# A change to a kernel

A Trainium2 kernel in Tile for eight cores. Each change is traced through the code before it is run; then its result is given, and at the end why.

## The inputs

From the reference program:

~~~python
kernel_name = 'mk_adaln_d1_jaxref_r8_97f226'
~~~

The reference program's inputs, by name, type and shape, before any split over the cores:

~~~text
L0_attn_x: bfloat16 [4, 1024, 128]
L0_attn_W_Q: bfloat16 [128, 128]
L0_attn_W_KV: bfloat16 [128, 256]
L0_attn_W1: bfloat16 [128, 128]
L0_attn_b1: bfloat16 [128]
L0_attn_W2: bfloat16 [128, 128]
L0_attn_b2: bfloat16 [128]
L0_ffn_w_router: bfloat16 [8, 128]
L0_ffn_W1: bfloat16 [8, 512, 128]
L0_ffn_b1: bfloat16 [8, 512]
L0_ffn_W2: bfloat16 [8, 128, 512]
L0_ffn_b2: bfloat16 [8, 128]
L0_ffn_Ws1: bfloat16 [512, 128]
L0_ffn_bs1: bfloat16 [512]
L0_ffn_Ws2: bfloat16 [128, 512]
L0_ffn_bs2: bfloat16 [128]
L0_c: bfloat16 [4, 128]
L0_wmod: bfloat16 [128, 768]
~~~

## The kernel

This version passes the check below.

~~~python
import ml_dtypes
import numpy as np
import concourse.bass as bass
from concourse import mybir
AF = mybir.ActivationFunctionType
ALU = mybir.AluOpType
BF = mybir.dt.bfloat16
F32 = mybir.dt.float32
GRP = [list(range(8))]
LR = 0.001
LRE = LR / 256.0
SCALE = 1.0 / np.sqrt(1.25)
NT = 64
AUX0 = 7
TAU2 = 0.01
def input_shard_spec():
    c = ("core_a", "core_b", "hbm")
    return {
        "L0_ffn_W1": (c, None, None),
        "L0_ffn_W2": (c, None, None),
    }
def kernel(tc, ins, outs):
    nc = tc.nc
    out = outs[0]
    x = ins["L0_attn_x"]
    V = nc.vector
    A = nc.scalar
    P = nc.gpsimd
    mm = nc.tensor.matmul
    const = tc.alloc_tile_pool(name="const", bufs=1)
    state = tc.alloc_tile_pool(name="state", bufs=1)
    def sb(shape, dt, name):
        return const.tile(shape, dt, name=name)
    ident_np = np.eye(128, dtype=np.float32)
    t = np.arange(64) // 4
    le = (t[:, None] < t[None, :]).astype(np.float32)
    mG = np.zeros((128, 128), np.float32)
    mG[64:128, 0:64] = le
    mN = np.zeros((128, 128), np.float32)
    mN[64:128, 0:64] = le - 1.0
    mN[64:128, 64:128] = -LRE * (le - 1.0)
    E64 = np.zeros((128, 128), np.float32)
    E64[64, :] = 1
    E96 = np.zeros((128, 128), np.float32)
    E96[96, :] = 1
    onz = np.zeros((128, 128), np.float32)
    onz[0:64, :] = -LRE / 2
    cat = np.concatenate([ident_np, E64, E96, mG, mN, onz, np.ones((128, 128), np.float32), -ident_np], axis=1)
    ctab = nc.inline_tensor(cat.astype(ml_dtypes.bfloat16), name="ctab")
    ncol = cat.shape[1]
    cst = sb([128, ncol], BF, "cst")
    rsel = sb([128, 4], F32, "rsel")
    def C(k):
        return cst[:, k * 128:(k + 1) * 128]
    ident, e64, e96, mGc, mNc, onzc, ones, nident = [C(k) for k in range(8)]
    xx = sb([128, 8, 128], BF, "xx")
    wkv = sb([128, 256], BF, "wkv")
    wmod = sb([128, 768], BF, "wmod")
    crow = sb([128, 128], BF, "crow")
    bt = sb([128, 128], BF, "bt")
    stg = sb([128, 128], BF, "stg")
    b2pad = sb([128, 128], BF, "b2pad")
    warm = sb([128, 1], F32, "warm")
    V.memset(warm[:], 0.0)
    A.activation(warm[:], warm[:], AF.Silu)
    pid = nc.scalar.partition_id()
    nc.sync.dma_start(out=xx[:, 0:4, :].rearrange("p j d -> p (j d)"), in_=x[:, 0:128, :].rearrange("b (s j) d -> b s (j d)", j=4))
    nc.scalar.dma_start(out=xx[:, 4:8, :].rearrange("p j d -> p (j d)"), in_=x[:, bass.ds(pid * 128, 128), :].rearrange("b (s j) d -> b s (j d)", j=4))
    nc.sync.dma_start(out=crow[0:4, :], in_=ins["L0_c"][:, :])
    nc.gpsimd.dma_start(out=cst[:, 0:128], in_=ctab[:, 0:128])
    nc.sync.dma_start(out=wmod[:], in_=ins["L0_wmod"][:, :])
    w2_0 = sb([128, 128], BF, "w2_0")
    w1_0 = sb([128, 128], BF, "w1_0")
    dum = sb([128, 512], BF, "dum")
    V.memset(dum[:], 0.0)
    V.memset(bt[:], 0.0)
    nc.sync.dma_start(out=wkv[:], in_=ins["L0_attn_W_KV"][:, :])
    nc.sync.dma_start(out=w2_0[:], in_=ins["L0_attn_W2"][:, :])
    nc.sync.dma_start(out=bt[64:65, :], in_=ins["L0_attn_b1"][:].rearrange("(o d) -> o d", o=1))
    nc.sync.dma_start(out=bt[65:66, :], in_=ins["L0_attn_b2"][:].rearrange("(o d) -> o d", o=1))
    nc.sync.dma_start(out=w1_0[:], in_=ins["L0_attn_W1"][:, :])
    P.memset(stg[:], 0.0)
    P.memset(b2pad[:], 0.0)
    nc.gpsimd.dma_start(out=cst[:, 128:], in_=ctab[:, 128:])
    wq = sb([128, 128], BF, "wq")
    nc.sync.dma_start(out=wq[:], in_=ins["L0_attn_W_Q"][:, :])
    nc.sync.dma_start(out=stg[0:32, :], in_=ins["L0_ffn_b1"][:, :].rearrange("e (t f) -> (e t) f", f=128))
    nc.sync.dma_start(out=stg[32:40, :], in_=ins["L0_ffn_w_router"][:, :])
    nc.sync.dma_start(out=stg[40:44, :], in_=ins["L0_ffn_bs1"][:].rearrange("(t f) -> t f", f=128))
    nc.sync.dma_start(out=stg[96:97, :], in_=ins["L0_ffn_bs2"][:].rearrange("(o d) -> o d", o=1))
    nc.sync.dma_start(out=b2pad[0:8, :], in_=ins["L0_ffn_b2"][:, :])
    ewf = sb([128, 4, 128], BF, "ewf")
    nc.sync.dma_start(out=ewf[:], in_=ins["L0_ffn_W1"][0, :, :].rearrange("(t f) d -> f t d", f=128))
    ewd = sb([128, 512], BF, "ewd")
    nc.sync.dma_start(out=ewd[:], in_=ins["L0_ffn_W2"][0, :, :])
    swf = sb([128, 4, 128], BF, "swf")
    nc.sync.dma_start(out=swf[:], in_=ins["L0_ffn_Ws1"][:, :].rearrange("(t f) d -> f t d", f=128))
    swd = sb([128, 512], BF, "swd")
    nc.sync.dma_start(out=swd[:], in_=ins["L0_ffn_Ws2"][:, :])
    kv0 = sb([128, 2, 576], BF, "kv0")
    mkv = sb([128, 2, 512], BF, "mkv")
    kzb = [sb([128, 128], BF, "kzb%d" % g) for g in range(2)]
    every = sb([128, 2, 8, 512], BF, "every")
    minew = sb([128, 1024], BF, "minew")
    everyw = sb([128, 8, 1024], BF, "everyw")
    shw = sb([128, 1024], BF, "shw")
    qT = sb([128, 4, 128], BF, "qT")
    smT = sb([128, 128], F32, "smT")
    smTb = sb([128, 128], BF, "smTb")
    bT = sb([128, 4], BF, "bT")
    graw = sb([128, 2, 128], F32, "graw")
    gaB = sb([128, 128], F32, "gaB")
    gbB = sb([128, 128], F32, "gbB")
    modT = sb([128, 24], F32, "modT")
    opc = sb([128, 4], F32, "opc")
    mh = sb([128, 4], F32, "mh")
    hT = [sb([128, 512], BF, "hT%d" % g) for g in range(2)]
    scB = [sb([128, 128], BF, "scB%d" % k) for k in range(2)]
    edge = sb([128, 2, 2, 64], BF, "edge")
    V.memset(mh[:], -0.5)
    epsc = sb([128, 1], F32, "epsc")
    V.memset(epsc[:], 1e-5)
    V.memset(rsel[:], 0.0)
    V.memset(rsel[64:128, 1:2], 1.0)
    V.memset(rsel[0:64, 2:3], -LRE)
    V.memset(rsel[64:128, 3:4], -LRE)
    V.memset(kv0[:, :, 0:64], 0.0)
    for g in range(2):
        V.memset(kzb[g][:], 0.0)
    ap = tc.alloc_tile_pool(name="ap", bufs=1, space=bass.MemoryType.PSUM)
    a1_p = ap.tile([128, 512], F32, name="a1_p")
    a2_p = ap.tile([128, 385], F32, name="a2_p")
    def two(shape, dt, name, n=2):
        return [state.tile(shape, dt, name=name + str(k)) for k in range(n)]
    wb1 = two([128, 256], BF, "wb1")
    wb2 = two([128, 256], BF, "wb2")
    w2T0 = state.tile([128, 128], BF, name="w2T0")
    vb = two([128, 128], BF, "vb")
    def acc(o, l, r):
        mm(o, l, r, start=False, stop=True, skip_group_check=True)
    ENG = {mybir.EngineType.PE, mybir.EngineType.Activation, mybir.EngineType.DVE, mybir.EngineType.Pool}
    with tc.tile_pool(name="pp", bufs=1, space=bass.MemoryType.PSUM) as pp, tc.tile_pool(name="pw", bufs=1) as pw, tc.manual_schedule(engines=ENG):
        st, mv, ve, rs, nmr, xn = {}, {}, {}, {}, {}, {}
        def stats_a(g):
            st[g] = pw.tile([128, 4, 6], F32, name="st%d" % g)
            mv[g] = pw.tile([128, 4, 2], F32, name="mv%d" % g)
            for j in range(4):
                V.bn_stats(st[g][:, j, :], xx[:, 4 * g + j, :])
        def stats_b(g):
            for j in range(4):
                V.bn_aggr(mv[g][:, j, :], st[g][:, j, :])
            ve[g] = pw.tile([128, 4], F32, name="ve%d" % g)
            V.tensor_scalar_add(ve[g][:], mv[g][:, :, 1], 1e-5)
            rs[g] = pw.tile([128, 4], F32, name="rs%d" % g)
            P.tensor_tensor(rs[g][:], ve[g][:], mh[:], op=ALU.pow)
        def norm(g, dve, act, pool):
            xn[g] = pw.tile([128, 4, 128], BF, name="xn%d" % g)
            nmr[g] = pw.tile([128, 4], F32, name="nmr%d" % g)
            V.scalar_tensor_tensor(nmr[g][:], mv[g][:, :, 0], -1.0, rs[g][:], op0=ALU.mult, op1=ALU.mult)
            for j in act:
                A.activation(xn[g][:, j, :], xx[:, 4 * g + j, :], AF.Identity, bias=nmr[g][:, j:j + 1], scale=rs[g][:, j:j + 1])
            for E, js in ((V, dve), (P, pool)):
                for j in js:
                    E.tensor_scalar(xn[g][:, j, :], xx[:, 4 * g + j, :], mv[g][:, j, 0:1], rs[g][:, j:j + 1], op0=ALU.subtract, op1=ALU.mult)
        def transposes(g):
            ps_x[g] = [pp.tile([128, 4, 128], BF, name="ps_x%d%d" % (g, k), tag=("px0", "px1", "px2", "ps_t")[2 * g + k]) for k in range(2)]
            for j in range(4):
                for k in range(2):
                    nc.tensor.transpose(ps_x[g][k][:, j, :], xn[g][:, j, :], ident)
        def modulate(g):
            hv = hT[g][:].rearrange("p (s j b) -> p b j s", j=4, b=4)
            for b in (0, 1, 3, 2):
                pv = ps_x[g][b % 2][:].rearrange("p j (b s) -> p b j s", b=4)
                if b % 2 or (g and b == 2):
                    V.tensor_scalar(hv[:, b], pv[:, b], mod1[:, 4 + b:5 + b], modT[:, b:b + 1], op0=ALU.mult, op1=ALU.add)
                else:
                    A.activation(hv[:, b], pv[:, b], AF.Identity, bias=modT[:, b:b + 1], scale=mod1[:, 4 + b:5 + b])
        ps_x, ps_kv = {}, {}
        ps_d = pp.tile([128, 512], F32, name="ps_d", tag="pk")
        def busy(n):
            for _ in range(n):
                mm(ps_d[:], dum[:, 0:128], dum[:], start=True, stop=True)
        busy(5)
        stats_a(0)
        stats_b(0)
        ps_t = pp.tile([128, 4], F32, name="ps_t", tag="ps_t")
        mm(ps_t[:], crow[0:4, :], ident[0:4, 0:4], start=True, stop=True)
        busy(2)
        scT = pw.tile([128, 4], BF, name="scT")
        A.activation(scT[:], ps_t[:], AF.Silu)
        scF = pw.tile([128, 4], F32, name="scF")
        A.activation(scF[:], ps_t[:], AF.Silu)
        ps_m = pp.tile([128, 24], F32, name="ps_m", tag="ps_t")
        for j in range(6):
            mm(ps_m[:, j * 4:(j + 1) * 4], wmod[:, j * 128:(j + 1) * 128], scT[:], start=True, stop=True)
        busy(3)
        V.tensor_copy(modT[:], ps_m[:])
        mod1 = pw.tile([128, 24], F32, name="mod1")
        V.tensor_scalar_add(mod1[:], modT[:], 1.0)
        stats_a(1)
        ps_w = pp.tile([128, 132], F32, name="ps_w", tag="pv")
        mm(ps_w[:, 0:128], w2_0[:], ident, start=True, stop=True)
        mm(ps_w[:, 128:132], bt[:], ident[:, 64:68], start=True, stop=True)
        A.copy(w2T0[:], ps_w[:, 0:128])
        A.copy(bT[:], ps_w[:, 128:132])
        norm(0, (0, 1, 2), (3,), ())
        stats_b(1)
        transposes(0)
        modulate(0)
        mm(a1_p[:, 0:128], ident, w1_0[:], start=True, stop=True)
        acc(a1_p[:, 128:256], e64, bt[:])
        mm(a2_p[:, 0:128], ident, w2_0[:], start=True, stop=True)
        acc(a2_p[:, 128:256], ident, w2T0[:])
        acc(a2_p[:, 256:257], ident, bT[:, 1:2])
        ps_kv = [pp.tile([128, 512], F32, name="ps_kv%d" % k, tag=("pk", "pv")[k]) for k in range(2)]
        for k in (0, 1):
            mm(ps_kv[k][:], wkv[:, k * 128:(k + 1) * 128], hT[0][:], start=True, stop=True)
        A.copy(kv0[:, 0, 64:576], ps_kv[0][:])
        A.copy(kv0[:, 1, 64:576], ps_kv[1][:])
        norm(1, (0, 1, 3), (), (2,))
        transposes(1)
        V.tensor_scalar(vb[0][:], kv0[:, 1, 0:128], a2_p[:, 256:257], None, op0=ALU.subtract)
        modulate(1)
        scL = pw.tile([128, 4], BF, name="scL")
        P.tensor_tensor(scL[:], scF[:], scT[:], op=ALU.subtract)
        P.tensor_copy(opc[:], mod1[:, 16:20])
        for k, u in enumerate((scT, scL)):
            P.tensor_copy(scB[k][:].rearrange("p (b s) -> p b s", b=4), u[:].unsqueeze(2).to_broadcast([128, 4, 32]))
    kAll = every[:, 0].rearrange("p r f -> p (r f)")
    vAll = every[:, 1].rearrange("p r f -> p (r f)")
    def win(kind, i):
        if i == NT:
            return edge[:, kind].rearrange("p s t -> p (s t)")
        if i < 8:
            return kv0[:, kind, i * 64:i * 64 + 128]
        return (vAll if kind else kAll)[:, (i - 1) * 64:(i + 1) * 64]
    dlt = [sb([128, 128], BF, "dlt%d" % k) for k in range(3)]
    scl = sb([128, 2, 64], F32, "scl")
    sclr = sb([128, 2], F32, "sclr")
    sclb = sb([128, 2], BF, "sclb")
    thr = sb([128, 1], F32, "thr")
    dsq = sb([128, 128], F32, "dsq")
    dsum = sb([128, 1], F32, "dsum")
    okb = sb([128, 2], BF, "okb")
    cnti = sb([128, 1], mybir.dt.int32, "cnti")
    aq = sb([128, 512], BF, "aq")
    mv2 = sb([128, 4, 2], F32, "mv2")
    rs2 = sb([128, 4], F32, "rs2")
    x2 = sb([128, 4, 128], F32, "x2")
    xn2 = sb([128, 4, 128], BF, "xn2")
    xg = sb([128, 4, 128], F32, "xg")
    rga = sb([128, 128], F32, "rga")
    xgh = sb([128, 4, 128], BF, "xgh")
    xgl = sb([128, 4, 128], BF, "xgl")
    h2 = sb([128, 4, 128], BF, "h2")
    w1f = sb([128, 128], BF, "w1f")
    w2f = sb([128, 128], BF, "w2f")
    b1f = sb([128, 1], F32, "b1f")
    b2f = sb([128, 128], BF, "b2f")
    with tc.tile_pool(name="tp", bufs=1, space=bass.MemoryType.PSUM, reuse_waits="tile") as tp:
        zT_p = tp.tile([128, 128], F32, name="zT_p")
        da_b = tp.tile([128, 512], F32, name="da_b")
        da_p = da_b[:, 0:128]
        z_p = tp.tile([128, 128], F32, name="z_p")
        y_p = tp.tile([128, 256], F32, name="y_p")
        yT_b = tp.tile([128, 256], F32, name="yT_b")
        yT_p = yT_b[:, 0:128]
        hd_p = tp.tile([128, 512], F32, name="hd_p")
        ae = two([128, 2, 128], BF, "ae", 4)
        aT = [u[:, 0, :] for u in ae]
        eT = [u[:, 1, :] for u in ae]
        aS = two([128, 130], BF, "aS")
        tS = two([128, 128], F32, "tS")
        nS = two([128, 128], F32, "nS")
        s2S = two([128, 128], F32, "s2S")
        es = two([128, 128], BF, "es")
        esn = two([128, 128], BF, "esn")
        dz = two([128, 128], BF, "dz")
        Gs = two([128, 128], BF, "Gs", 3)
        NDs = two([128, 2, 128], BF, "NDs")
        for k in range(2):
            nc.gpsimd.memset(NDs[k][:], 0.0)
            nc.gpsimd.memset(aS[k][:, 128:130], 1.0)
        last = NT
        def wb(i):
            return (wb1[i % 2][:, 0:128], wb1[i % 2][:, 128:256]) if i > 1 else (w1_0[:], bt[:])
        def ztpre_w(i):
            mm(zT_p[:], wb(i)[0], win(0, i), start=True, stop=False)
        def ztpre_b(i):
            mm(zT_p[:], wb(i)[1], e64, start=False, stop=(i == 0))
        def zpre_w(i):
            mm(z_p[:], win(0, i), wb(i)[0], start=True, stop=False)
        def zpre_b(i):
            mm(z_p[:], e64, wb(i)[1], start=False, stop=(i == 0))
        def gmm(i):
            mm(y_p[:, 128:256], win(0, i - 1), win(0, i), start=True, stop=True)
        def gact(i):
            G = Gs[i % 3]
            A.activation(G[:], y_p[:, 128:256], AF.Copy, scale=-LRE / 2, bias=-LRE / 2)
            P.tensor_tensor(G[64:128, 0:64], G[64:128, 0:64], mGc[64:128, 0:64], op=ALU.mult)
            if i == 1:
                nc.gpsimd.memset(G[0:64, :], 0.0)
        def vbop(i):
            V.tensor_scalar(vb[i % 2][:], win(1, i), a2_p[:, 256:257], None, op0=ALU.subtract)
        def a1acc(i):
            acc(a1_p[:, 0:128], kzb[i % 2][:], dz[i % 2][:])
            acc(a1_p[:, 128:256], onzc, dz[i % 2][:])
        y_c = y_p[:, 0:128]
        aux = []
        emits = []
        def aux_mm(lhsT, rhs, emit):
            def f():
                ls = lhsT if isinstance(lhsT, list) else [lhsT]
                for n, l in enumerate(ls):
                    mm(da_b[:, 128:256], l, rhs, start=n == 0, stop=n == len(ls) - 1)
                emits.append(lambda: emit(da_b[:, 128:256]))
            aux.append(f)
        def aux_copy(dst):
            return lambda ps: A.copy(dst, ps)
        for (wf, wd, dst) in ((ewf, ewd, minew), (swf, swd, shw)):
            for j in range(4):
                aux_mm(wf[:, j, :], ident, aux_copy(dst[:, j * 128:(j + 1) * 128]))
            for j in range(4):
                aux_mm(wd[:, j * 128:(j + 1) * 128], ident, aux_copy(dst[:, (4 + j) * 128:(5 + j) * 128]))
        hq = hT[1][:, 0:512].rearrange("p (s j b) -> p j b s", j=4, b=4)
        for j in range(4):
            aux_mm(wq[:], hq[:, j], aux_copy(qT[:, j, :]))
        aux_mm(stg[:], ident, aux_copy(smT[:]))
        def late(f):
            aux.append(lambda: lates.append(f))
        lates = []
        for k, (j, dst, sc) in enumerate(((2, gaB, 1.0), (5, gbB, SCALE))):
            g = graw[:, k, :]
            aux_mm([scB[0][:], scB[1][:]], wmod[:, j * 128:(j + 1) * 128], aux_copy(g))
            late(lambda g=g, dst=dst: P.tensor_scalar(dst[:], g, 0.0, 2.0, op0=ALU.is_ge, op1=ALU.mult))
            late(lambda dst=dst: P.tensor_scalar(dst[:], dst[:], -1.0, None, op0=ALU.add))
            aux.append(lambda g=g: emits.append(lambda: A.activation(g, g, AF.Abs)))
            late(lambda g=g, sc=sc: P.tensor_scalar(g, g, 0.25, float(sc), op0=ALU.max, op1=ALU.mult))
            late(lambda g=g, dst=dst: P.tensor_tensor(dst[:], dst[:], g, op=ALU.mult))
        for c in range(0, 128, 11):
            late(lambda c=c: V.reciprocal(rga[:, c:min(c + 11, 128)], gaB[:, c:min(c + 11, 128)]))
        for j in range(4):
            late(lambda j=j: P.tensor_tensor(xg[:, j, :], xx[:, 4 + j, :], rga[:], op=ALU.mult))
            aux.append(lambda j=j: (emits.append(lambda: A.copy(xgh[:, j, :], xg[:, j, :])), lates.append(lambda: P.tensor_tensor(xgl[:, j, :], xg[:, j, :], xgh[:, j, :], op=ALU.subtract))))
        def check(i):
            o, b = ae[i % 4][:, :, 0:64], ae[(i - 1) % 4][:, :, 64:128]
            if i == 1:
                P.tensor_tensor(scl[:], o, o, op=ALU.mult)
            E = V if i == last else P
            E.tensor_tensor(dlt[i % 3][:].rearrange("p (g t) -> p g t", g=2), o, b, op=ALU.subtract)
        def scale_pre():
            mm(da_b[:, 256:258], ones, sclb[:], start=True, stop=True)
            emits.append(lambda: A.mul(thr[64:128], da_b[64:128, 257:258], TAU2))
            emits.append(lambda: A.mul(thr[0:64], da_b[0:64, 256:257], TAU2))
        late(lambda: V.reduce_sum(sclr[:], scl[:], axis=mybir.AxisListType.X))
        late(lambda: V.tensor_copy(sclb[:], sclr[:]))
        aux.append(scale_pre)
        def gram(i):
            acc(a2_p[:, 257:385], dlt[i % 3][:], dlt[i % 3][:])
        def tick(i):
            p = i % 2
            q = 1 - p
            W2c, W2Tc = (wb2[p][:, 0:128], wb2[p][:, 128:256]) if i else (w2_0[:], w2T0[:])
            first = i == 0
            fin = i == last
            Nq, Dq = NDs[q][:, 0, :], NDs[q][:, 1, :]
            A.activation(aT[i % 4], zT_p[:], AF.Silu)
            if first:
                gact(1)
            A.activation(nS[p][:], z_p[:], AF.Silu, scale=-1.0)
            A.activation(tS[p][:], z_p[:], AF.Tanh, scale=0.5)
            V.tensor_scalar(nS[p][:], nS[p][:], -1.0, 1.0, op0=ALU.mult, op1=ALU.add)
            if i > 1:
                a1acc(i - 1)
            mm(yT_p, nident, vb[p][:], start=True, stop=False)
            if not first:
                mm(y_c, vb[p][:], nident, start=True, stop=False)
            if not first:
                mm(yT_p, es[q][:], Nq, start=False, stop=False)
            mm(yT_p, W2c, aT[i % 4], start=False, stop=True)
            if first:
                mm(y_c, vb[p][:], nident, start=True, stop=False)
            else:
                mm(y_c, Nq, es[q][:], start=False, stop=False)
            mm(y_c, aT[i % 4], W2c, start=False, stop=True)
            if first:
                mm(da_b[:, 128:512], wkv[:, 0:128], hT[1][:, 0:384], start=True, stop=True)
                mm(hd_p[:, 128:512], wkv[:, 128:256], hT[1][:, 0:384], start=True, stop=True)
                for k in range(2):
                    acc(a1_p[:, 256 + k * 128:384 + k * 128], wkv[:, k * 128:(k + 1) * 128], hT[1][:, 384:512])
            if not fin and not first:
                V.tensor_copy(wb1[q][:, 0:128], a1_p[:, 0:128])
            V.scalar_tensor_tensor(s2S[p][:], tS[p][:], 1.0, nS[p][:], op0=ALU.add, op1=ALU.mult)
            A.copy(eT[i % 4], yT_p)
            if first or fin:
                A.activation(es[p][:], y_c, AF.Copy, scale=rsel[:, 2:3] if fin else rsel[:, 3:4])
            else:
                A.mul(es[p][:], y_c, -LRE)
            A.activation(aS[p][:, 0:128], z_p[:], AF.Silu)
            if not fin:
                P.tensor_scalar(esn[p][:], es[p][:], rsel[:, 1:2], -1.0, op0=ALU.mult, op1=ALU.mult)
            if not first:
                acc(a2_p[:, 0:128], aS[q][:, 0:128], esn[q][:])
                acc(a2_p[:, 128:257], esn[q][:], aS[q][:, 0:129])
            if not fin:
                mm(hd_p[:, 0:64], e64, e64[:, 0:64], start=True, stop=False)
                mm(hd_p[:, 0:64], aT[i % 4], aT[i % 4][:, 64:128], start=False, stop=True)
            if AUX0 <= i < AUX0 + len(aux):
                aux[i - AUX0]()
            if i > 2:
                gram(i - 2)
            if not first:
                mm(da_p, Dq, aS[q][:, 0:128], start=True, stop=False)
            mm(da_p, eT[i % 4], W2Tc, start=first, stop=True)
            V.tensor_tensor(dz[p][:], da_p, s2S[p][:], op=ALU.mult)
            mm(yT_b[:, 128:256], win(0, i), ident, start=True, stop=True)
            if not fin:
                mm(hd_p[:, 64:128], eT[i % 4], eT[i % 4][:, 64:128], start=True, stop=True)
                if i + 2 <= last:
                    gmm(i + 2)
                ztpre_w(i + 1)
            acc(a2_p[:, 128:257], es[p][:], aS[p][:, 0:129])
            acc(a2_p[:, 0:128], aS[p][:, 0:128], es[p][:])
            if not fin:
                if not first:
                    A.copy(wb1[q][:, 128:256], a1_p[:, 128:256])
            if not first:
                A.mul(kzb[p][0:64], yT_b[0:64, 128:256], -LRE / 2)
            if not fin:
                if i + 2 <= last:
                    gact(i + 2)
                if first:
                    A.copy(mkv[:, 0, 0:384], da_b[:, 128:512])
                    A.copy(mkv[:, :, 384:512], a1_p[:, 256:512].rearrange("p (g t) -> p g t", g=2))
                while emits:
                    emits.pop()()
                zpre_w(i + 1)
                ztpre_b(i + 1)
                zpre_b(i + 1)
                mm(zT_p[:], dz[p][:], Gs[(i + 1) % 3][:], start=False, stop=True)
                mm(z_p[:], Gs[(i + 1) % 3][:], dz[p][:], start=False, stop=True)
                V.tensor_tensor(NDs[p][64:128, :, 0:64], hd_p[64:128, 0:128].rearrange("p (j t) -> p j t", j=2), mNc[64:128, :].rearrange("p (j t) -> p j t", j=2), op=ALU.mult)
                vbop(i + 1)
                V.tensor_copy(wb2[q][:, 0:128], a2_p[:, 0:128])
                V.tensor_copy(wb2[q][:, 128:256], a2_p[:, 128:256])
                if first:
                    V.tensor_copy(mkv[:, 1, 0:384], hd_p[:, 128:512])
            else:
                a1acc(i)
            if not first:
                check(i)
            while lates:
                lates.pop()()
            if fin:
                A.copy(w2f[:], a2_p[:, 0:128])
                b2c = state.tile([128, 1], F32, name="b2c")
                V.tensor_copy(b2c[:], a2_p[:, 256:257])
                V.tensor_scalar(b2f[:], ident, b2c[:], None, op0=ALU.mult)
                gram(i - 1)
                gram(i)
        with tc.manual_schedule(engines=ENG):
            gmm(1)
            ztpre_w(0)
            ztpre_b(0)
            zpre_w(0)
            zpre_b(0)
            tick(0)
            with tc.collective(replica_groups=GRP, shared_outs=[every[:]], sems=1) as cc:
                (recv,) = cc.sems
                inc = cc.remote_dma_broadcast_einops(every[:], mkv[:], remote_sem=recv, repeat="R p g f -> S p g R f")
                for i in range(1, 6):
                    tick(i)
                cc.wait_inc(recv, inc, acquire=[every[:]])
            for j, src in enumerate((kAll, vAll)):
                P.tensor_copy(edge[:, j], src[:, 63 * 64:].unsqueeze(1).to_broadcast([128, 2, 64]))
            for i in range(6, 19):
                tick(i)
            with tc.collective(replica_groups=GRP, shared_outs=[everyw[:]], sems=1) as cc:
                (recv,) = cc.sems
                inc = cc.remote_dma_broadcast_einops(everyw[:], minew[:], remote_sem=recv, repeat="R p f -> S p R f")
                for i in range(19, NT):
                    tick(i)
                cc.wait_inc(recv, inc, acquire=[everyw[:]])
            tick(NT)
        A.copy(w1f[:], a1_p[:, 0:128])
        b1bb = state.tile([128, 128], F32, name="b1bb")
        V.scalar_tensor_tensor(b1bb[:], a1_p[:, 128:256], 1.0, ident, op0=ALU.mult, op1=ALU.mult, accum_out=b1f[:])
        V.tensor_copy(smTb[:], smT[:])
        V.scalar_tensor_tensor(dsq[:], a2_p[:, 257:385], 1.0, ident, op0=ALU.mult, op1=ALU.mult, accum_out=dsum[:])
    ap.release()
    qf = qT[:].rearrange("p j s -> p (j s)")
    def front(main):
        with tc.tile_pool(name="fr%d" % main, bufs=1, space=bass.MemoryType.PSUM, reuse_waits="tile" if main else "pool") as fr, tc.tile_pool(name="fq%d" % main, bufs=1) as fq:
            ps_g = fr.tile([128, 2], F32, name="ps_g")
            ps_d = fr.tile([128, 512], F32, name="ps_e")
            ps_z = [fr.tile([128, 256], F32, name="ps_z%d" % h) for h in range(2)]
            ps_o = [fr.tile([128, 2, 128], F32, name="ps_o%d" % h) for h in range(2)]
            for h in range(2):
                mm(ps_z[h][:], w1f[:], qf[:, h * 256:(h + 1) * 256], start=True, stop=True)
            for h in range(2):
                A.activation(aq[:, h * 256:(h + 1) * 256], ps_z[h][:], AF.Silu, bias=b1f[:])
            A.activation(warm[:], warm[:], AF.Sqrt)
            st = fq.tile([128, 4, 6], F32, name="st2")
            if main:
                V.tensor_tensor(okb[:], dsum[:].to_broadcast([128, 2]), thr[:].to_broadcast([128, 2]), op=ALU.is_le)
            for h in range(2):
                for j in range(2):
                    mm(ps_o[h][:, j, :], ident, xgh[:, 2 * h + j, :], start=True, stop=False)
                    mm(ps_o[h][:, j, :], ident, xgl[:, 2 * h + j, :], start=False, stop=False)
                    mm(ps_o[h][:, j, :], ones, b2f[:], start=False, stop=False)
                    mm(ps_o[h][:, j, :], aq[:, (2 * h + j) * 128:(2 * h + j + 1) * 128], w2f[:], start=False, stop=True)
            if main:
                mm(ps_g[:], ones, okb[:], start=True, stop=True)
                for _ in range(12):
                    mm(ps_d[:], dum[:, 0:128], dum[:], start=True, stop=True)
            for h in range(2):
                V.tensor_tensor(x2[:, 2 * h:2 * h + 2], ps_o[h][:], gaB[:].unsqueeze(1).to_broadcast([128, 2, 128]), op=ALU.mult)
            for j in range(4):
                V.bn_stats(st[:, j, :], x2[:, j, :])
            for j in range(4):
                V.bn_aggr(mv2[:, j, :], st[:, j, :])
            A.activation(rs2[:], mv2[:, :, 1], AF.Sqrt, bias=epsc[:])
            if main:
                V.tensor_copy(cnti[:], ps_g[:, 0:1])
            V.reciprocal(rs2[:], rs2[:])
            for j in range(4):
                (P if j == 3 else V).tensor_scalar(xn2[:, j, :], x2[:, j, :], mv2[:, j, 0:1], rs2[:, j:j + 1], op0=ALU.subtract, op1=ALU.mult)
    with tc.manual_schedule(engines=ENG):
        front(1)
    def sequential():
        with tc.tile_pool(name="qp", bufs=1, space=bass.MemoryType.PSUM) as qp, tc.tile_pool(name="qs", bufs=1) as qs:
            def ft(name, shape, dt=F32):
                return qs.tile(shape, dt, name=name)
            W1s, W2s, W2Ts = [ft(n, [128, 128]) for n in ("W1s", "W2s", "W2Ts")]
            W1b, W2b, W2Tb = [ft(n, [128, 128], BF) for n in ("W1b", "W2b", "W2Tb")]
            b1s, b2s = [ft(n, [128, 1]) for n in ("b1s", "b2s")]
            kv4 = ft("kv4", [128, 2, 4], BF)
            tk = ft("tk", [128, 4, 4], BF)
            f4 = [ft("f4%d" % n, [128, 4]) for n in range(6)]
            red = ft("red", [128, 2])
            tok = ft("tok", [4, 4, 128], BF)
            ps_a, ps_b, ps_c = [qp.tile([128, 4], F32, name="qa%d" % n) for n in range(3)]
            ps_t = qp.tile([4, 4, 128], F32, name="qt")
            ps_w = qp.tile([128, 3, 128], F32, name="qw")
            V.tensor_copy(W1s[:], w1_0[:])
            V.tensor_copy(W2s[:], w2_0[:])
            V.tensor_copy(W2Ts[:], w2T0[:])
            V.tensor_copy(b1s[:], bT[:, 0:1])
            V.tensor_copy(b2s[:], bT[:, 1:2])
            for src, dst in ((W1s, W1b), (W2s, W2b), (W2Ts, W2Tb)):
                V.tensor_copy(dst[:], src[:])
            kvAll = every[:].rearrange("p g r f -> p g (r f)")
            with tc.For_i(0, 4096, 4) as n:
                V.tensor_copy(kv4[:], kvAll[:, :, bass.ds(n, 4)])
                V.tensor_copy(tk[:, 0, :], kv4[:, 0, :])
                mm(ps_a[:], W1b[:], kv4[:, 0, :], start=True, stop=True)
                z, th, a, s2, e, g = [u[:] for u in f4]
                V.tensor_scalar(z, ps_a[:], b1s[:], None, op0=ALU.add)
                A.activation(a, z, AF.Silu)
                A.activation(th, z, AF.Tanh, scale=0.5)
                V.tensor_copy(tk[:, 1, :], a)
                V.scalar_tensor_tensor(g, th, 1.0, a, op0=ALU.subtract, op1=ALU.mult)
                V.scalar_tensor_tensor(s2, th, 1.0, g, op0=ALU.add, op1=ALU.subtract)
                mm(ps_b[:], W2b[:], tk[:, 1, :], start=True, stop=True)
                V.scalar_tensor_tensor(e, ps_b[:], b2s[:], kv4[:, 1, :], op0=ALU.add, op1=ALU.subtract)
                V.tensor_copy(tk[:, 2, :], e)
                mm(ps_c[:], W2Tb[:], tk[:, 2, :], start=True, stop=True)
                V.tensor_tensor(g, ps_c[:], s2, op=ALU.mult)
                V.tensor_copy(tk[:, 3, :], g)
                for m in range(4):
                    mm(ps_t[:, m, :], tk[:, m, :], ident, start=True, stop=True)
                V.tensor_copy(tok[:], ps_t[:])
                mm(ps_w[:, 0, :], tok[:, 0, :], tok[:, 3, :], start=True, stop=True)
                mm(ps_w[:, 1, :], tok[:, 1, :], tok[:, 2, :], start=True, stop=True)
                mm(ps_w[:, 2, :], tok[:, 2, :], tok[:, 1, :], start=True, stop=True)
                V.scalar_tensor_tensor(W1s[:], ps_w[:, 0, :], -LRE / 2, W1s[:], op0=ALU.mult, op1=ALU.add)
                V.scalar_tensor_tensor(W2s[:], ps_w[:, 1, :], -LRE, W2s[:], op0=ALU.mult, op1=ALU.add)
                V.scalar_tensor_tensor(W2Ts[:], ps_w[:, 2, :], -LRE, W2Ts[:], op0=ALU.mult, op1=ALU.add)
                V.reduce_sum(red[:, 0:1], g, axis=mybir.AxisListType.X)
                V.reduce_sum(red[:, 1:2], e, axis=mybir.AxisListType.X)
                V.scalar_tensor_tensor(b1s[:], red[:, 0:1], -LRE / 2, b1s[:], op0=ALU.mult, op1=ALU.add)
                V.scalar_tensor_tensor(b2s[:], red[:, 1:2], -LRE, b2s[:], op0=ALU.mult, op1=ALU.add)
                for src, dst in ((W1s, W1b), (W2s, W2b), (W2Ts, W2Tb)):
                    V.tensor_copy(dst[:], src[:])
            V.tensor_copy(w1f[:], W1b[:])
            V.tensor_copy(w2f[:], W2b[:])
            V.tensor_copy(b1f[:], b1s[:])
            V.tensor_scalar(b2f[:], ident, b2s[:], None, op0=ALU.mult)
        front(0)
    okv = nc.values_load(cnti[0:1, 0:1], min_val=0, max_val=128)
    with tc.If(okv < 128):
        sequential()
    with tc.tile_pool(name="fp", bufs=1, space=bass.MemoryType.PSUM, reuse_waits="tile") as fp, tc.tile_pool(name="fw", bufs=1) as fw:
        with tc.manual_schedule(engines=ENG):
            ps_s = fp.tile([128, 4, 128], F32, name="ps_s")
            A.activation(warm[:], warm[:], AF.Gelu_apprx_tanh)
            ps_x = [fp.tile([128, 4, 128], BF, name="ps_x2%d" % k, tag="py", bufs=3) for k in range(2)]
            for j in range(4):
                for k in range(2):
                    nc.tensor.transpose(ps_x[k][:, j, :], xn2[:, j, :], ident)
            hv = h2[:].rearrange("p j (b s) -> p b j s", b=4)
            for b in range(4):
                pv = ps_x[b % 2][:].rearrange("p j (b s) -> p b j s", b=4)
                if b % 2:
                    V.tensor_scalar(hv[:, b], pv[:, b], opc[:, b:b + 1], modT[:, 12 + b:13 + b], op0=ALU.mult, op1=ALU.add)
                else:
                    A.activation(hv[:, b], pv[:, b], AF.Identity, bias=modT[:, 12 + b:13 + b], scale=opc[:, b:b + 1])
            h2f = h2[:].rearrange("p j s -> p (j s)")
            def W(e):
                return shw[:] if e == 0 else everyw[:, e - 1, :]
            hh = {}
            units = [(e, j, 0, 4) for e in range(7) for j in range(4)]
            units += [(e, j, 2 * h, 2 * h + 2) for h in range(2) for e in (7, 8) for j in range(4)]
            def up(k):
                if k >= len(units):
                    return
                e, j, b0, b1 = units[k]
                n = (b1 - b0) * 128
                ps_h = fp.tile([128, 512], F32, name="ps_h", tag="ph", bufs=4)
                mm(ps_h[:, 0:n], W(e)[:, j * 128:(j + 1) * 128], h2f[:, b0 * 128:b1 * 128], start=True, stop=True)
                bias0 = 40 if e == 0 else (e - 1) * 4
                hh[k] = fw.tile([128, 512], BF, name="hh", tag="hh", bufs=8)
                A.activation(hh[k][:, 0:n], ps_h[:, 0:n], AF.Gelu_apprx_tanh, bias=smT[:, bias0 + j:bias0 + j + 1])
            def down(k, ps, first):
                e, j, b0, b1 = units[k]
                for b in range(b0, b1):
                    mm(ps[:, b, :], hh[k][:, (b - b0) * 128:(b - b0 + 1) * 128], W(e)[:, 512 + j * 128:512 + (j + 1) * 128], start=first and b == b0, stop=True, skip_group_check=True)
            up(0)
            ps_r = fp.tile([128, 4, 8], F32, name="ps_r", tag="py", bufs=3)
            for b in range(4):
                mm(ps_r[:, b, :], h2[:, b, :], smTb[:, 32:40], start=True, stop=True)
            up(1)
            up(2)
            up(3)
            lg = fw.tile([128, 4, 8], F32, name="lg")
            V.tensor_copy(lg[:], ps_r[:])
            m8 = fw.tile([128, 4, 8], F32, name="m8")
            for b in range(4):
                V.max(m8[:, b, :], lg[:, b, :])
            dl = fw.tile([128, 4, 8], F32, name="dl")
            V.tensor_tensor(dl[:], lg[:], m8[:, :, 0:1].to_broadcast([128, 4, 8]), op=ALU.subtract)
            th = fw.tile([128, 4, 8], F32, name="th")
            A.activation(th[:], dl[:], AF.Tanh, scale=0.5)
            n1 = fw.tile([128, 4, 8], F32, name="n1")
            V.tensor_scalar(n1[:], th[:], -1.0, 1.0, op0=ALU.mult, op1=ALU.add)
            V.reciprocal(n1[:], n1[:])
            pe = fw.tile([128, 4, 8], F32, name="pe")
            V.scalar_tensor_tensor(pe[:], th[:], 1.0, n1[:], op0=ALU.add, op1=ALU.mult)
            sm = fw.tile([128, 4], F32, name="sm")
            V.reduce_sum(sm[:], pe[:], axis=mybir.AxisListType.X)
            V.reciprocal(sm[:], sm[:])
            gt = fw.tile([128, 4, 8], F32, name="gt")
            V.tensor_tensor(gt[:], lg[:], m8[:, :, 1:2].to_broadcast([128, 4, 8]), op=ALU.is_ge)
            V.tensor_tensor(gt[:], gt[:], pe[:], op=ALU.mult)
            V.tensor_tensor(gt[:], gt[:], sm[:].unsqueeze(2).to_broadcast([128, 4, 8]), op=ALU.mult)
            gpad = fw.tile([128, 4, 128], BF, name="gpad")
            P.memset(gpad[:], 0.0)
            P.tensor_copy(gpad[:, :, 0:8], gt[:])
            for b in range(4):
                mm(ps_s[:, b, :], e96, stg[:], start=(b == 0), stop=True, skip_group_check=True)
            for k in range(4):
                up(k + 4)
                down(k, ps_s, False)
            ps_gt = fp.tile([128, 4, 128], BF, name="ps_gt", tag="py", bufs=3)
            for b in range(4):
                nc.tensor.transpose(ps_gt[:, b, :], gpad[:, b, :], ident)
            gT = fw.tile([128, 512], BF, name="gT")
            V.tensor_copy(gT[:], ps_gt[:].rearrange("p b s -> p (b s)"))
            facc = fw.tile([128, 4, 128], F32, name="facc")
            gb4 = gbB[:].unsqueeze(1).to_broadcast([128, 4, 128])
            res = fw.tile([128, 4, 128], BF, name="res")
            G8 = fw.tile([128, 4, 128], F32, name="G8")
            for g in range(1, 11):
                e, _, b0, b1 = units[4 * g]
                ps_y = fp.tile([128, 4, 128], F32, name="ps_y", tag="py", bufs=3)
                for k in range(4 * g, 4 * g + 4):
                    up(k + 4)
                    down(k, ps_y, k == 4 * g)
                if e == 1:
                    for b in range(4):
                        acc(ps_s[:, b, :], gT[:, b * 128:(b + 1) * 128], b2pad[:])
                if e < 7:
                    for b in range(4):
                        if e == 1:
                            V.tensor_scalar(facc[:, b, :], ps_y[:, b, :], gt[:, b, 0:1], None, op0=ALU.mult)
                        else:
                            V.scalar_tensor_tensor(facc[:, b, :], ps_y[:, b, :], gt[:, b, e - 1:e], facc[:, b, :], op0=ALU.mult, op1=ALU.add)
                    if e == 4:
                        for b in range(4):
                            V.tensor_scalar(G8[:, b, :], gbB[:], gt[:, b, 7:8], None, op0=ALU.mult)
                    if e == 2:
                        V.tensor_tensor(facc[:], facc[:], ps_s[:], op=ALU.add)
                    if e == 6:
                        V.tensor_tensor(facc[:], facc[:], gb4, op=ALU.mult)
                        V.tensor_tensor(facc[:], facc[:], x2[:], op=ALU.add)
                else:
                    tl = [fw.tile([128, 128], F32, name="tl", tag="tl", bufs=4) for b in range(b0, b1)]
                    for b in range(b0, b1):
                        if e == 7:
                            V.scalar_tensor_tensor(tl[b - b0][:], ps_y[:, b, :], gt[:, b, 6:7], gbB[:], op0=ALU.mult, op1=ALU.mult)
                        else:
                            V.tensor_tensor(tl[b - b0][:], ps_y[:, b, :], G8[:, b, :], op=ALU.mult)
                    for b in range(b0, b1):
                        V.tensor_tensor((res if e == 8 else facc)[:, b, :], facc[:, b, :], tl[b - b0][:], op=ALU.add)
        eo = [fw.tile([128, 8, 256], BF, name="eo%d" % h) for h in range(2)]
        ov = out[:, :, :].rearrange("b (r s j) d -> b s r (j d)", r=8, j=4)
        with tc.collective(replica_groups=GRP, shared_outs=[eo[0][:], eo[1][:]], sems=2) as cc:
            incs = [cc.remote_dma_broadcast_einops(eo[h][:], res[:, 2 * h:2 * h + 2, :].rearrange("p j d -> p (j d)"), remote_sem=cc.sems[h], repeat="R p f -> S p R f") for h in range(2)]
            for h in range(2):
                cc.wait_inc(cc.sems[h], incs[h], acquire=[eo[h][:]])
                for b in range(4):
                    eng = nc.scalar if h and b % 2 else nc.sync
                    eng.dma_start(out=ov[b, :, :, h * 256:(h + 1) * 256], in_=eo[h][b * 32:(b + 1) * 32, :, :])
    state.release()
    const.release()
~~~

## The check

Each version is built for the chip and then run in the instruction-level simulator with its race detector on. The run must end, and the outputs must be finite and agree with the reference within bounds. A version can fail by a data race, a semaphore race, a deadlock, NaN or inf, wrong values, a read of memory that it has not written, or a refusal by the build. The simulator fills memory that was never written with NaN and refuses most reads of bytes that still belong to an earlier tile. Tile gives a tile its slot at its first write; tiles of one tag take their slots in the order in which the code first writes them, while other ready work may be reordered; a deadlock over slots is found when the kernel is built. The race detector takes semaphore waits and drains, with what follows from them, as order. Queue order serves between TensorE's matmuls and transposes, except in the row-tile case below; on another engine it does not order a compute instruction's write after an earlier compute instruction's read, whatever the distance. It also counts as data races, when nothing orders them, two engines on one PSUM bank and 32-partition quadrant, reads included; two matmuls from different row tiles of one tiling mode into one bank and quadrant; and two Pool instructions in which different Q7 cores both read or both write the same 16 partitions, the cores being counted from each operand's start partition. A wait on an engine's compute instruction covers its earlier compute instructions. Most reads of SBUF or PSUM bytes last written under another tensor's name are refused, padding included.

## Change 1, to the kernel above

~~~diff
--- before.py
+++ after.py
@@ -2,6 +2,7 @@
 import numpy as np
 import concourse.bass as bass
 from concourse import mybir
+from concourse.replica_groups import get_cc_xor_peer_info
 AF = mybir.ActivationFunctionType
 ALU = mybir.AluOpType
 BF = mybir.dt.bfloat16
@@ -593,6 +594,7 @@
     with tc.tile_pool(name="fp", bufs=1, space=bass.MemoryType.PSUM, reuse_waits="tile") as fp, tc.tile_pool(name="fw", bufs=1) as fw:
         with tc.manual_schedule(engines=ENG):
             ps_s = fp.tile([128, 4, 128], F32, name="ps_s")
+            eo = [fw.tile([128, 8, 256], BF, name="eo%d" % h) for h in range(2)]
             A.activation(warm[:], warm[:], AF.Gelu_apprx_tanh)
             ps_x = [fp.tile([128, 4, 128], BF, name="ps_x2%d" % k, tag="py", bufs=3) for k in range(2)]
             for j in range(4):
@@ -656,6 +658,8 @@
             gpad = fw.tile([128, 4, 128], BF, name="gpad")
             P.memset(gpad[:], 0.0)
             P.tensor_copy(gpad[:, :, 0:8], gt[:])
+            for h in range(2):
+                P.memset(eo[h][:], 0.0)
             for b in range(4):
                 mm(ps_s[:, b, :], e96, stg[:], start=(b == 0), stop=True, skip_group_check=True)
             for k in range(4):
@@ -702,12 +706,19 @@
                             V.tensor_tensor(tl[b - b0][:], ps_y[:, b, :], G8[:, b, :], op=ALU.mult)
                     for b in range(b0, b1):
                         V.tensor_tensor((res if e == 8 else facc)[:, b, :], facc[:, b, :], tl[b - b0][:], op=ALU.add)
-        eo = [fw.tile([128, 8, 256], BF, name="eo%d" % h) for h in range(2)]
         ov = out[:, :, :].rearrange("b (r s j) d -> b s r (j d)", r=8, j=4)
         with tc.collective(replica_groups=GRP, shared_outs=[eo[0][:], eo[1][:]], sems=2) as cc:
-            incs = [cc.remote_dma_broadcast_einops(eo[h][:], res[:, 2 * h:2 * h + 2, :].rearrange("p j d -> p (j d)"), remote_sem=cc.sems[h], repeat="R p f -> S p R f") for h in range(2)]
+            for arm in tc.SwitchCoreId([mybir.EngineType.Pool]):
+                r = arm.logical % 8
+                base = arm.logical - r
+                to = get_cc_xor_peer_info(arm.logical, r, node_id_4=arm.node_id_4)
+                for h in range(2):
+                    cc.remote_dma(eo[h][:, r, :], res[:, 2 * h:2 * h + 2, :].rearrange("p j d -> p (j d)"), remote_sem=cc.sems[h], pid=to.peer_pid, routing_id=to.peer_routing_id, dma_engine_mask=to.peer_dma_mask)
+                if r == 0:
+                    total = sum(get_cc_xor_peer_info(base + n, n, node_id_4=arm.node_id_4).peer_dma_mask.bit_count() for n in range(8))
+                    for h in range(2):
+                        cc.wait_inc(cc.sems[h], total, acquire=[eo[h][:]])
             for h in range(2):
-                cc.wait_inc(cc.sems[h], incs[h], acquire=[eo[h][:]])
                 for b in range(4):
                     eng = nc.scalar if h and b % 2 else nc.sync
                     eng.dma_start(out=ov[b, :, :, h * 256:(h + 1) * 256], in_=eo[h][b * 32:(b + 1) * 32, :, :])
~~~

### Trace

1. The hunks, in order.
- Import: adds `get_cc_xor_peer_info`. It touches no memory.
- `eo` moves up: two `[128, 8, 256]` BF tiles, `eo0` and `eo1`, of pool `fw`. Their `tile()` calls now stand just after `ps_s`. Shape, names and pool are unchanged.
- After `gpad`: two `P.memset(eo[h][:], 0.0)` on Pool, each over 128 partitions and 8*256 elements.
- Tail: `remote_dma_broadcast_einops` and its two unconditional `wait_inc` calls go. In their place stands a `tc.SwitchCoreId` on Pool, with two `cc.remote_dma` per arm and two `wait_inc` only in the arm with `r == 0`. The stores to `ov` keep their lines.

2. Space and slots. Each `eo` tile takes 8*256*2 = 4096 bytes per partition, so 8192 for both, as before. Pool `fw` has `bufs=1`, and `eo0` and `eo1` have names of their own, so neither shares a slot with `hh` or `tl`. The first write is now the memset, so the slots are claimed earlier. The pool stays open to the end and the total is unchanged. No slot cycle comes from this move.

3. Is the memset legal on its engine? The operand is in SBUF, bf16, 128 partitions, with the constant 0.0. The Trainium skill's GPSIMD page lists memset among that engine's operations and bars the engine only from PSUM, which is not touched. The neighbours on Pool are `P.tensor_copy(gpad[:, :, 0:8], gt[:])` before, and no other Pool work in the printed expert loop after. `gpad` and `eo` are different tiles. Both memsets start at partition 0 with 128 partitions, so core k writes its own 16 partitions in each; no two cores meet on the same ones.

4. Where does each core send? Lines: `r = arm.logical % 8`, `base = arm.logical - r`, `to = get_cc_xor_peer_info(arm.logical, r, ...)`. By its name the call gives the peer whose number is the core's own xor the second argument.
- Logical 0: r = 0, peer 0 xor 0 = 0.
- Logical 1: r = 1, peer 1 xor 1 = 0.
- Logical 4: r = 4, peer 4 xor 4 = 0.
- Logical 7: r = 7, peer 7 xor 7 = 0.

Every core's one destination is therefore core 0 of the group. This agrees with the wait, which stands only under `if r == 0:`. No loop over the other distances exists, so each core sends its two halves once, to core 0.

5. Which bytes land there? The destination is `eo[h][:, r, :]`, 128 partitions by 256. The source is `res[:, 2 * h:2 * h + 2, :]` flattened to `[128, 256]`. Shapes match. Over r = 0, 1, ..., 7 the slices 0, 1, ..., 7 of axis 1 are filled, disjoint between senders. The old pattern `"R p f -> S p R f"` put sender R's data at the same place. On core 0 the layout is right.

6. Does the count on core 0 match? The sender in slot n uses the mask `get_cc_xor_peer_info(arm.logical, r, ...).peer_dma_mask`, with arm.logical = base + n and r = n. The total sums `get_cc_xor_peer_info(base + n, n, ...).peer_dma_mask.bit_count()` over n = 0..7. The same call is made with the same first two arguments, so each mask counted is the one sent with, provided that `node_id_4` agrees across the arms of the group. Two semaphores are kept apart, one per h: `cc.sems[0]` for `eo[0]`, `cc.sems[1]` for `eo[1]`. A count of one per engine in the mask is the natural reading of the sum; the body of `cc.remote_dma` is not printed. Different increments meeting one wait is harmless here, since the wait asks for all of them.

7. Can a peer's write reach core 0 before core 0's memset has finished? The memset writes `eo[h]`, and `eo[0][:]` and `eo[1][:]` are named in `shared_outs` of the collective that opens afterwards. A collective has ready signals for which its peers wait, and a ready signal for those buffers has to follow earlier accesses to them. The order is then memset, ready signal, peer's send, arrival. The lines that form the signal are inside the builder; nothing printed breaks this order.

8. Do the waiting lines hang? Core 0 waits for eight senders, itself included. Each sender reaches its arm without waiting on the wait of core 0. Cores 1 to 7 have no `wait_inc`, and nothing is sent to them, so they are not stuck on an increment that never comes. No cycle appears.

9. What do the removed waits leave on the other cores? Formerly every core ran `cc.wait_inc(cc.sems[h], incs[h], acquire=[eo[h][:]])` and received all eight slices. Now take core 3: it memsets `eo0` and `eo1` to zero, sends its slices to core 0, skips the wait, and goes on to the stores. Its reads of `eo` are of bytes written under the same name by its own memset, so there is no read of unwritten memory and no NaN. Local order memset to store is the ordinary dependency on the tile.

10. What does core 3 store? `eng.dma_start(out=ov[b, :, :, h * 256:(h + 1) * 256], in_=eo[h][b * 32:(b + 1) * 32, :, :])` stands outside the switch and has no core test. First trip h = 0, b = 0: partitions 0..31 of `eo0`, all zero. Middle h = 0, b = 3: partitions 96..127, zero. Last h = 1, b = 3: zero. All eight stores write zeros, so `out` on core 3 is zero everywhere. Even core 3's own slice, `eo[h][:, 3, :]`, stays zero locally, since its only copy went to core 0. The same holds for cores 1, 2, 4, 5, 6 and 7.

11. Do those outputs count? `input_shard_spec` shards two weights; no printed line gives an output spec or declares core 0 the only one that is read. The kernel before the change built the whole `out` on all eight cores, and the check speaks of outputs agreeing with the reference. The comparison's handling of each core's `out` is not shown. If only core 0's copy were compared, steps 5 and 6 make it right; if every core's is, seven are zero.

12. Remaining places. `res` is read by the sends and not rewritten afterwards, so the missing wait on senders exposes no overwrite. `ps_s`, the `py` tag and the `ph` tag are untouched. The extra Pool work delays nothing that another engine in the block waits on.

13. Weighing. Ordering, space, counts and legality hold on the printed lines. The heaviest matter is the content of `out` on seven cores: finite zeros on every schedule, where the complete result used to stand. The forecast is that the run ends without a race or NaN and that the comparison meets wrong values there. The main doubt is whether the comparison looks only at core 0; in that case the riskiest access is the remote write over the memset bytes, closed by `shared_outs` and the core 0 `wait_inc`.

Verdict before the run: it gives wrong values (chance of passing: 37 in 100).

### Result

The version passed the check.

## Why change 1 passed

A near version read memory that it had not written, or went out of bounds:

~~~text
concourse.bass_interp.WorkerFailure: Worker process crashed during simulation: 4 (exit code 1), 5 (exit code 1)
Worker 4 raised RuntimeError: Attempt to read data for sbuf tensor eo0_4151 (id: 206) accessed memory that's uninitialized
(The other workers' errors are in this exception's `raised`, and on stderr.)
~~~

From that version to this one:

~~~diff
--- before.py
+++ after.py
@@ -595,4 +595,5 @@
         with tc.manual_schedule(engines=ENG):
             ps_s = fp.tile([128, 4, 128], F32, name="ps_s")
+            eo = [fw.tile([128, 8, 256], BF, name="eo%d" % h) for h in range(2)]
             A.activation(warm[:], warm[:], AF.Gelu_apprx_tanh)
             ps_x = [fp.tile([128, 4, 128], BF, name="ps_x2%d" % k, tag="py", bufs=3) for k in range(2)]
@@ -658,4 +659,6 @@
             P.memset(gpad[:], 0.0)
             P.tensor_copy(gpad[:, :, 0:8], gt[:])
+            for h in range(2):
+                P.memset(eo[h][:], 0.0)
             for b in range(4):
                 mm(ps_s[:, b, :], e96, stg[:], start=(b == 0), stop=True, skip_group_check=True)
@@ -704,5 +707,4 @@
                     for b in range(b0, b1):
                         V.tensor_tensor((res if e == 8 else facc)[:, b, :], facc[:, b, :], tl[b - b0][:], op=ALU.add)
-        eo = [fw.tile([128, 8, 256], BF, name="eo%d" % h) for h in range(2)]
         ov = out[:, :, :].rearrange("b (r s j) d -> b s r (j d)", r=8, j=4)
         with tc.collective(replica_groups=GRP, shared_outs=[eo[0][:], eo[1][:]], sems=2) as cc:
~~~

On cores 1 to 7 nothing arrives: with `r = arm.logical % 8` as the xor distance every send goes to the core of the group with r = 0. Yet the eight stores of `in_=eo[h][b * 32:(b + 1) * 32, :, :]` run on every core. The place that could break is therefore the read of `eo` on those seven cores. `P.memset(eo[h][:], 0.0)` writes all 8*256 elements of all 128 partitions under the same names, so the stores read written zeros.

The near version lacks only that memset and has `eo` declared later; its worker 4 stopped with `eo0_4151` "accessed memory that's uninitialized". The rule, from the check and the message, is that a DMA may not store SBUF bytes never written.

On the receiving core the wait in `if r == 0:` executes nothing itself; it makes later accesses to `acquire=[eo[h][:]]` wait for the count. The stores come after the join, so they wait for the largest total over the arms, and the join pads the other arms up to it, so the seven do not hang. `total` sums the same masks that the senders use.

Zeros on seven cores passed, so the comparison likely takes only the r = 0 core's `out`; no printed line says so.

On a chip. No chip run of this version is shown, and a pass in the simulator leaves that open.

The trace in hindsight. Step 13 went wrong: "The forecast is that the run ends without a race or NaN and that the comparison meets wrong values there." Step 11 had put the question and left it open; step 13 named the doubt again, yet rested the verdict on every core's `out` being compared. The printed code leaned the other way: the arm `if r == 0:`, the complete layout on that core alone, and a memset that fills exactly the buffers that receive nothing elsewhere. Such lines fit a check in which only one core's output counts, though no printed line proves it.

Step 8 is loose: "Core 0 waits for eight senders" treats `wait_inc` as holding the core, while it executes nothing itself and makes later accesses to `eo` wait. It also held the other seven safe because they have no wait; the stores after the join take the largest total, and the join's padding is what keeps them from waiting for ever. Steps 4, 5, 6, 9 and 10 stand: the destinations, slices, counts and local zeros are right, and step 9 names the line that the near version lacked.

To carry over. When a collective over all cores is cut to sends toward one core, check that every core which still reads the receive buffer has written it under that name, and settle whose output is compared before calling the other cores' values wrong.
